# A change to a kernel

A Trainium2 kernel in raw Bass. Each change is traced through the code before it is run; then its result is given, and at the end why.

## The inputs

From the reference program:

~~~python
kernel_name = 'mk_flamingo_gated_d2_seqx_r8_3fdc34'
~~~

The reference program's inputs, by name, type and shape:

~~~text
x: float32 [4, 256, 256]
itok_BxS_13_99985: int32 [4, 256]
ctx_2048: float32 [4, 256, 256]
mask_BxSxS2_ff0: float32 [4, 256, 256]
g_xattn: float32 [2]
g_ffn: float32 [2]
L0_ffn_w_gate: float32 [1024, 256]
L0_ffn_w_up: float32 [1024, 256]
L0_ffn_w_down: float32 [256, 1024]
L1_xattn_wq: float32 [256, 256]
L1_xattn_bq: float32 [256]
L1_xattn_wk: float32 [256, 256]
L1_xattn_bk: float32 [256]
L1_xattn_wv: float32 [256, 256]
L1_xattn_bv: float32 [256]
L1_xattn_wo: float32 [256, 256]
L1_xattn_bo: float32 [256]
L1_ffn_positions: int32 [2, 128]
L1_ffn_ln1_w: float32 [256]
L1_ffn_ln2_w: float32 [256]
L1_ffn_q_w: float32 [3072, 256]
L1_ffn_kv_w: float32 [4160, 256]
L1_ffn_o_w: float32 [256, 2048]
L1_ffn_gate_w: float32 [16, 256]
L1_ffn_w1: float32 [16, 352, 256]
L1_ffn_w2: float32 [16, 256, 176]
L1_ffn_sh_gu_w: float32 [704, 256]
L1_ffn_sh_down_w: float32 [256, 352]
~~~

## The kernel

This version passes the check below. Parts that the changes do not touch are left out, as marked.

~~~python
import concourse.bass as bass
from concourse import mybir
from contextlib import ExitStack
P = 128
B, S, D = 4, 256, 256
T = B * S // P
TB = S // P
C = D // P
E0 = 4
VOCAB = 12500
F0 = 1024
FC = F0 // P
# ... lines 13 to 22 left out
HALF = I1 // 2
# ... lines 24 to 37 left out
def flamingo(nc, x, itok, ctxT, mask, gates, w_gate, w_up, w_down, wq, wkT, wvT, wo, bq, bk, bv, bo,
# ... lines 39 to 42 left out
    with ctx:
# ... lines 44 to 47 left out
        xs = sb("xs", [P, T, D])
# ... lines 49 to 94 left out
        DN_EARLY = 8
        def dn_rows(s):
            e = E1 + s if s < 2 else s - 2
            parts = []
            for half in range(2):
                at, lo = e * I1 + HALF * half, 0
                while lo < HALF:
                    c, p = divmod(at + lo, P)
                    hi = min(HALF, lo + P - p)
                    parts.append((half, lo, hi, p, c))
                    lo = hi
# ... lines 106 to 248 left out
        vec_step, pow_in, pow_out = sem("vec_step"), sem("pow_in"), sem("pow_out")
# ... lines 250 to 270 left out
        e_gu, e_th, e_act, e_at, e_ah, e_al, e_dn, e_yr, e_ys = (
            sem("e_" + n) for n in "gu th act at ah al dn yr ys".split())
# ... lines 273 to 301 left out
        UNITS = ([("S", t, k) for t in range(HEAD) for k in range(2)] + [("R", r, 0) for r in range(BLOCKS)]
# ... lines 303 to 310 left out
        UNITS_N = len(UNITS)
        SUM_OF = {u: u if u[0] == "R" else (u[0], u[1], 1) for u in UNITS}
        S_ORDER = {key: n for n, key in enumerate(key for key in SUMS if key[0] == "S")}
        YIN = [(3, 0, T, 3840), (2, 0, T, 8352), (1, 0, T, 39936), (0, 0, T // 2, 5888), (0, T // 2, T, 10400)]
        def yin(part, t):
            k, lo, hi, at = YIN[part]
            return arm[:, at + D * (t - lo):at + D * (t - lo) + D]
# ... lines 318 to 341 left out
        def _(sp):
# ... lines 343 to 374 left out
            for s in range(EX):
                if s == DN_EARLY:
                    sp.wait_ge(d_a, B * NH)
                for half, lo, hi, p, c in dn_rows(s):
                    sp.dma_start(dn_slot(s + 1)[lo:hi, D * half:D * half + D],
                                 w_moe[p:p + hi - lo, WCH * c + 4 * P:WCH * c + WCH]).then_inc(
# ... lines 381 to 389 left out
            for part, (k, lo, hi, at) in enumerate(YIN):
# ... lines 391 to 393 left out
                rows = ytab[TOPK * P * lo:TOPK * P * hi, :].rearrange("(t p k) n -> p t k n", p=P, k=TOPK)[:, :, k, :]
                sp.dma_start(arm[:, at:at + D * (hi - lo)].rearrange("p (t n) -> p t n", n=D),
                             rows).then_inc(ld_y[part], 16)
# ... lines 397 to 455 left out
        def _(dve):
# ... lines 457 to 494 left out
            def stacked(rows, stage, hi, lo):
                rows = rows.rearrange("p (h d) -> p h d", d=XD)
                s = stage.rearrange("p (h k d) -> p h k d", h=XH, d=XD)
                step(V.tensor_copy(s[:, :, hi, :], rows[:, :, None, :].broadcast_to([P, XH, 2, XD])))
                return V.tensor_tensor(s[:, :, lo, :], rows, s[:, :, 0, :], ALU.subtract)
# ... lines 500 to 697 left out
            def vo_read(key):
# ... lines 699 to 703 left out
                if kind in "TX":
# ... lines 705 to 714 left out
                    hi, lo = (xT2[:, l, :, P * t:P * t + P] for l in range(2))
                    step(V.tensor_scalar(hi, full, XSCALE, None, ALU.mult))
                    V.scalar_tensor_tensor(lo, full, XSCALE, hi, ALU.mult, ALU.subtract).then_inc(d_xT2, 1)
# ... lines 718 to 784 left out
            def split_lo(kind, n):
                hi, lo = split_out(kind, n)
                dve.wait_ge(w_hi, SPLIT[kind, n] + 1)
                V.scalar_tensor_tensor(lo, split_in(kind, n), WSCALE, hi, ALU.mult, ALU.subtract).then_inc(w_lo, 1)
# ... lines 789 to 925 left out
                step(V.tensor_scalar(keep, keep, 0.0, None, ALU.is_lt))
            def e_weights(t):
                r = t % 2
                L = lg[:, r, :, :]
                mx8, pr, keep, w, r1, r2 = (L[:, i, :] for i in range(6))
                step(V.tensor_tensor(w, keep, pr, ALU.mult))
                step(V.tensor_reduce(mx8[:, 9:10], w, AX.X, ALU.add))
                step(V.reciprocal(mx8[:, 10:11], mx8[:, 9:10]))
                run(V.tensor_scalar(wts[:, r, :], w, mx8[:, 10:11], None, ALU.mult))
                if t == 0:
                    dve.wait_ge(pool_made, 11)
                step(V.tensor_copy(kb[:, t, :], keep))
                V.tensor_tensor(kbs[:, t + 1, :], kbs[:, t, :], keep, ALU.add).then_inc(e_w, 1)
                dve.wait_ge(e_w, t + 1)
            V.tensor_copy(trib[:, :], tri[:, :]).then_inc(trib_ready, 1)
            V.tensor_scalar(triu[:, :], tri[:, :], 0.0, None, ALU.is_lt).then_inc(trib_ready, 1)
            G = B * NH
            for i in range(STEPS):
                b, h = divmod(i, NH)
                if 4 <= i < G + 4:
                    d_attn_lo(i - 4)
                if i == 0:
                    d_qk_lo(0)
                    split_lo("v", 0)
                    split_lo("v", 1)
                for key in vo_step(i, False):
                    if key[:2] != ("T", 0):
                        vo_read(key)
                if 1 <= i <= G:
                    d_softmax(i - 1)
                if 1 <= i < G:
                    d_qk_lo(i)
                if i == 6:
                    ln_diagonals()
                for key in vo_step(i, True):
                    vo_read(key)
                if 1 <= i <= G:
                    d_normalise(i - 1)
                if i in SPLIT_AT:
                    split_lo(*SPLIT_AT[i])
                for u in range(TB):
                    before, after = TB * (b - 1) + u, TB * (b + 1) + u
                    if b >= 1 and h in (5, 6):
                        (e_square, e_scale)[h - 5](before)
                    if b + 1 < B and h in (u, 2 + u, 4 + u):
                        (d_stats, d_square, d_scale)[h // 2](after)
                    if b >= 1 and h in (11 + u, 13 + u):
                        (e_route, e_weights)[(h - 11) // 2](before)
                if b >= 1 and h == 4:
                    d_add(b - 1)
            def expert_x_lo(r):
                dve.wait_ge(e_xh, r + 1)
                V.scalar_tensor_tensor(xgT[:, r % XB, 1, :], bank[3 + r % 2][:, 0:D], XSCALE,
                                       xgT[:, r % XB, 0, :], ALU.mult, ALU.subtract).then_inc(e_xl, 1)
            def expert_rows(r):
                dve.wait_ge(ld_x[r % XB], 16 * (r // XB + 1))
                step(V.tensor_tensor_reduce(out=junk[:, :], in0=xg[:, r % XB, D:XROW], in1=hot[:, r, :], scale=1.0,
                                            scalar=0.0, op0=ALU.mult, op1=ALU.add, accum_out=dstf[:, r:r + 1]))
                V.tensor_scalar(dstI[:, r:r + 1], dstf[:, r:r + 1], spare[:, r % XB:r % XB + 1], float(BIG), ALU.min,
                                ALU.add).then_inc(e_dst, 1)
            def expert_act(n):
                g = thE[:, n % 2, :]
                gate, up = bank[n % 3][:, 0:I1], bank[n % 3][:, I1:2 * I1]
                dve.wait_ge(e_th, n + 1)
                step(V.scalar_tensor_tensor(g, g, 1.0, gate, ALU.add, ALU.mult))
                if n >= 2:
                    dve.wait_ge(e_at, n - 1)
                V.scalar_tensor_tensor(actE[:, n % 2, :], g, ASCALE, up, ALU.mult, ALU.mult).then_inc(e_act, 1)
            def expert_a_lo(n):
                dve.wait_ge(e_ah, n + 1)
                V.tensor_tensor(aT[:, n % 2, 1, :], bank[5][0:HALF, 0:D], aT[:, n % 2, 0, :],
                                ALU.subtract).then_inc(e_al, 1)
            def shared_out(n):
                kind, t, k = UNITS[n]
                dve.wait_ge(e_dn, n + 1)
                V.scalar_tensor_tensor(hid[:, t, :], bank[6 + SUM[kind, t] % 2][:, 0:D], YSCALE, hid[:, t, :], ALU.mult,
                                       ALU.add).then_inc(e_ys, 1)
                dve.wait_ge(e_ys, S_ORDER[kind, t] + 1)
                run(V.scalar_tensor_tensor(xs[:, t, :], hid[:, t, :], tg[:, 3:4], xs[:, t, :], ALU.mult, ALU.add))
            def combine(part, t):
# ... lines 1006 to 1012 stand in the diff
            for n in range(UNITS_N + 3):
                for u in range(TB):
                    t = T - TB + u
                    if n in (0, 1):
                        (e_square, e_scale)[n](t)
                    if n in (4, 5):
                        (e_route, e_weights)[n - 4](t)
                for key in LATE_AT.get(n, ()):
                    vo_read(key)
                if 3 <= n and UNITS[n - 3][0] == "S" and UNITS[n - 3][2] == 1:
                    shared_out(n - 3)
                if n + 2 < UNITS_N and UNITS[n + 2][0] == "R":
                    expert_x_lo(UNITS[n + 2][1])
                    expert_rows(UNITS[n + 2][1])
                if 4 + n < EX:
                    split_lo("dn", 4 + n)
                if n < UNITS_N:
# ... lines 1030 to 1037 stand in the diff
            A = nc.scalar
            for dst, src, n in ((ident[:, :], ident_d, "consts"),
                                (gcol[:, :], gates, "gates"), (tok_i[:, :], itok, "tok"),
                                (hid[:, 0:2, :], wq, "wqo"), (hid[:, 2:4, :], wo, "wqo"),
                                (gw[:, :, :], gate_wT, "late"), (bvb[:, :], bv, "biases"),
                                (bqb[:, :], bq, "biases"), (bkb, bk, "biases"), (bob[:, :], bo, "biases"),
                                (ln1_sb[:, :], ln1c, "late"), (ln2_sb[:, :], ln2c, "late")):
                act.dma_start(dst, src).then_inc(ld[n], 16)
            act.wait_ge(ld["gates"], 16)
            A.activation(tg[:, :], gcol[:, :], ACT.Tanh).then_inc(tg_ready, 1)
            def copy(dst, src, s):
                A.copy(dst, src).then_inc(s, 1)
            def a_hT(t):
                act.wait_ge(a_hTp, t + 1)
                if t >= 1:
                    act.wait_ge(a_z, 2 * t)
                copy(hT[:, :, :], bank[misc_bank("Th", t)][:, 0:D], a_hTs)
            def a_tanh(t):
                act.wait_ge(a_zsel, t + 1)
                if t >= 1:
                    act.wait_ge(a_gu, t)
                A.activation(ubuf, zbuf, ACT.Tanh, scale=0.5).then_inc(a_th, 1)
            def a_guT(t):
                act.wait_ge(a_guTp, t + 1)
                if t >= 1:
                    act.wait_ge(a_y, t)
                copy(guT[:, :, :], bank[misc_bank("Tg", t)][:, 0:D], a_guTs)
            def b_xT(t):
                act.wait_ge(b_xqTp, t + 1)
                if t >= 1:
                    act.wait_ge(b_gu, 2 * t)
                copy(qTb[:, 0, :, :], halfs(misc_bank("TxB", t))[:, 0:D], b_xqTs)
            def b_tanh(t, j):
                n = 2 * t + j
                act.wait_ge(b_gu, n + 1)
                act.wait_ge(b_xq, t + 1)
                if n >= 2:
                    act.wait_ge(b_p, n - 1)
                A.activation(thB[:, j, :], bank[0][:, :], ACT.Tanh, scale=cb[:, t, 3:4]).then_inc(b_th, 1)
            def b_qT(t):
                act.wait_ge(b_qTp, t + 1)
                if t >= 1:
                    act.wait_ge(b_d, t)
                copy(qTB, halfs(misc_bank("TqB", t))[:, 0:F0], b_qTs)
            def b_scale(t):
                act.wait_ge(b_cols, t + 1)
                A.activation(pB, pB, ACT.Identity, bias=magic[:, 0:1], scale=cb[:, t, 7:8]).then_inc(b_scaled, 1)
            def c_xT(t):
                act.wait_ge(c_xqTp, t + 1)
                if t >= 1:
                    act.wait_ge(c_qp, t)
                copy(qTb[:, 1, :, :], halfs(misc_bank("TxC", t))[:, 0:D], c_xqTs)
            def c_query_hi(t):
                act.wait_ge(c_qf, t + 1)
                if t == 0:
                    act.wait_ge(stage_zero, 1)
                else:
                    act.wait_ge(c_qTp, t)
                rows = hbuf[:, 2, :].rearrange("p (h d) -> p h d", d=XD)
                s = qstage.rearrange("p (h k d) -> p h k d", h=XH, d=XD)
                copy(s[:, :, 0:2, :], rows[:, :, None, :].broadcast_to([P, XH, 2, XD]), c_qhi)
            def c_qT(t):
                act.wait_ge(c_qTp, t + 1)
                if t >= 2:
                    act.wait_ge(c_s, T * (t - 1))
                copy(qTC[:, t % 2, :, :], bank[misc_bank("TqC", t)][:, :].bitcast(fp16), c_qTs)
            def c_exp(t, k):
                if k % 2 == 0:
                    act.wait_ge(c_nm, XG * t + k // 2 + 1)
                for h in range(2 * k, 2 * k + 2):
                    sc = scores[:, t % 2, h, :]
                    ins = A.activation(sc, sc, ACT.Exp, bias=nmC[:, t % 2, h:h + 1])
                ins.then_inc(c_p, 1)
            def c_pT(t, n):
                act.wait_ge(c_pTp, T * t + n + 1)
                if t >= 1:
                    act.wait_ge(c_pv, XG * (t - 1) + n // 2 + 1)
                copy(probT[:, 2 * n:2 * n + 2, :, :], bank[5][:, :], c_pTs)
            def c_oT_(t):
                act.wait_ge(c_pv, XG * (t + 1))
# ... lines 1118 to 1145 left out
            def split_hi(kind, n):
# ... lines 1147 to 1152 left out
                if kind == "dn":
                    part = "dn0" if n < DN_EARLY else "dn1"
                    act.wait_ge(ld[part], DN_PARTS[part])
# ... lines 1156 to 1309 left out
            for n in range(UNITS_N + 3):
                if n >= 3 and UNITS[n - 3][0] == "R":
                    expert_out(n - 3)
                if n + 2 < UNITS_N and UNITS[n + 2][0] == "R":
# ... lines 1314 to 1316 left out
                if n < UNITS_N:
# ... lines 1318 to 1320 left out
                if 1 <= n <= UNITS_N:
                    expert_a_hi(n - 1)
        @block.tensor
        def _(pe):
# ... lines 1325 to 1763 left out
            for n in range(UNITS_N + 2):
                for key in LATE_AT.get(n, ()):
                    vo_make(key)
                if n + 2 < UNITS_N and UNITS[n + 2][0] == "R":
# ... lines 1768 to 1772 left out
                if n < UNITS_N:
                    expert_gate_up(n, experts.get(n))
                if 1 <= n <= UNITS_N:
# ... lines 1776 to 1846 left out
~~~

## The check

Each version is built for the chip and then run in the instruction-level simulator with its race detector on. The run must end, and the outputs must be finite and agree with the reference within bounds. A version can fail by a data race, a semaphore race, a deadlock, NaN or inf, wrong values, a read of memory that it has not written, or a refusal by the build. The simulator fills memory that was never written with NaN and refuses most reads of bytes that still belong to an earlier tile. The race detector takes semaphore waits and drains, with what follows from them, as order. Queue order serves between TensorE's matmuls and transposes, except in the row-tile case below; on another engine it does not order a compute instruction's write after an earlier compute instruction's read, whatever the distance. It also counts as data races, when nothing orders them, two engines on one PSUM bank and 32-partition quadrant, reads included; two matmuls from different row tiles of one tiling mode into one bank and quadrant; and two Pool instructions in which different Q7 cores both read or both write the same 16 partitions, the cores being counted from each operand's start partition. A wait on an engine's compute instruction covers its earlier compute instructions. Most reads of SBUF or PSUM bytes last written under another tensor's name are refused, padding included.

## Change 1, to the kernel above

~~~diff
--- before.py
+++ after.py
@@ -1006,7 +1006,7 @@
                 k, lo, hi, at = YIN[part]
                 if t == lo:
                     dve.wait_ge(ld_y[part], 16)
-                if t == lo and lo == 0:
+                if t == lo or part == 0 and t % 3 == 0:
                     settle()
                 ins = V.scalar_tensor_tensor(xs[:, t, :], yin(part, t), ws[:, t, k:k + 1], xs[:, t, :], ALU.mult, ALU.add)
                 ins.then_inc(e_out, 1) if k == 0 else run(ins)
@@ -1030,8 +1030,11 @@
                     expert_act(n)
                 if 1 <= n <= UNITS_N:
                     expert_a_lo(n - 1)
+                if n >= UNITS_N:
+                    for t in range(T)[3 * (n - UNITS_N):3 * (n - UNITS_N) + 3]:
+                        combine(0, t)
             for part, (k, lo, hi, at) in enumerate(YIN):
-                for t in range(lo, hi):
+                for t in range(lo, hi) if part else ():
                     combine(part, t)
         @block.scalar
         def _(act):
~~~

### Trace

1. Hunks in order.
   - Hunk 1 changes the settle condition in `combine`, from `t == lo and lo == 0` to `t == lo or part == 0 and t % 3 == 0`. It touches only waits on the DVE queue.
   - Hunk 2 adds, for `n >= UNITS_N`, the calls `combine(0, t)` inside the unit loop. They touch `xs`, `yin(0, t)` in `arm`, `ws[:, t, 3:4]`, `ld_y[0]` and whatever `run` counts.
   - Hunk 2 also empties the later loop for part 0 through `range(lo, hi) if part else ()`.

2. Coverage. T = 4*256/128 = 8. The loop is `range(UNITS_N + 3)`, so n - UNITS_N is 0, 1, 2. The slices of `range(T)` are [0:3] = 0,1,2, then [3:6] = 3,4,5, then [6:9] = 6,7. All eight tiles are met once. YIN[0] is (3, 0, 8, 3840), the same range the old loop walked. Parts 1 to 4 still run over their full ranges, and `ins.then_inc(e_out, 1) if k == 0` belongs to parts 3 and 4 only, so the e_out total stays 8.

3. Does the load get its wait? At n = UNITS_N, t = 0 = lo gives `dve.wait_ge(ld_y[part], 16)`. The SP line is one DMA per part with `.then_inc(ld_y[part], 16)`, each part having its own semaphore. The Trainium skill's DMA page says the full 16 means all data landed, and only one DMA counts here. Tiles 1 to 7 follow on the same queue, behind that wait.

4. Can DVE now block on something that needs DVE's own later work? Behind the wait at n = UNITS_N stand only part 0's own combines, `shared_out(UNITS_N-2)` and `shared_out(UNITS_N-1)`, where they are S units with k = 1, plus parts 1 to 4. `expert_act(UNITS_N-1)` was issued at n = UNITS_N-1, and `expert_a_lo(UNITS_N-1)` stands directly before the new loop in the same trip. `expert_x_lo` and `expert_rows` end at n = UNITS_N-3 at the latest. PE therefore has everything from DVE for the last down product, unless it needs a sum bank freed. Banks are `6 + SUM % 2`, so the last sum reuses the bank of the sum two back. With the last pair being one S tile, the previous S tile, one sum back, ended at unit UNITS_N-3, and its `shared_out` comes earlier in trip UNITS_N; the sum two back ended earlier still. With R units last, ACT's `expert_out` frees the banks. An S unit with k = 1 at UNITS_N-2 holds the other bank from the last unit's sum. No cycle appears.

5. ACT: `expert_a_hi(n - 1)` ends at n = UNITS_N, and `expert_out` serves R units only. The printed part has no need for a later e_ys. SP issues part 0 first in `enumerate(YIN)`, so parts 1 to 4, whose combines come later on DVE, cannot hold it up. The waits in lines 381 to 393, which guard the `arm` region and `ytab`, are left out; a wait there on the final e_ys would deadlock, but no printed line shows one.

6. Accesses to `xs[:, t]` on DVE, where queue order alone is not enough. In trip UNITS_N, any `shared_out` ends in `run(...)` on xs, then `settle()` at t = 0 precedes combines 0,1,2, which write disjoint tiles. Trip UNITS_N+1 settles at t = 3. In trip UNITS_N+2, `shared_out(UNITS_N-1)` may write xs of the last tile (7, say), then t = 6 has 6 % 3 == 0 and settles before combines 6 and 7. Each slice starts at a multiple of 3, so none is missed. The bodies of `run` and `settle` are left out; the old code relied on them for this same pairing across parts.

7. The reverse order: could a combine write xs[t] and a later `shared_out` touch the same tile unsettled? Before its xs write, `shared_out` waits `dve.wait_ge(e_ys, S_ORDER[kind, t] + 1)` on a DVE instruction issued after the combine. A wait on an engine's compute instruction covers its earlier compute instructions, so this closes whatever the unit order is.

8. Later parts. Part 1, t = 0, settles and covers every part 0 write. Parts 2 and 3 settle at t = 0 likewise. Part 4, t = 4, now settles too; its tiles were last written in part 2, already settled at part 3. The extra wait targets increments already issued, so it cannot hang.

9. Other operands. `ws` column 3 is read only after ld_y[0]; its writer is in left-out lines. The added code writes no PSUM and nothing new in `arm`. The operands are the same SBUF fp views with a [P,1] scalar as before. Addition order into xs may differ from before only by fp32 rounding. The loop variable `t` shadows nothing read afterwards; `combine` takes it as an argument.

10. Weighing. Coverage, ordering on xs and the load wait all close. The riskiest new access is combine(0, 7) after the last shared_out in trip UNITS_N+2, closed by the settle at t = 6. What remains is the earlier blocking on ld_y[0] against unseen SP waits. The forecast is a pass.

Verdict before the run: it passes the check (chance of passing: 85 in 100).

### Result

The version passed the check.

## Why change 1 passed

A near version failed with a data race:

~~~text
RaceCondition: Single-core race (core 0)
READ(xs) without proper synchronization with prior op WRITE(xs) which is DVE instruction #2278, but this READ is only synchronized with DVE instructions through #2277.
Prior Instruction I-5431 : DVE TensorScalarPtr wait:S[e_ys]>=8 out=[dt.float32@xs_set+1792:[[2048, 128], [1, 256]]] in=[dt.float32@hid_set+1792:[[2048, 128], [1, 256]], dt.float32@tg_set+3:[[4, 128], [1, 1]], dt.float32@xs_set+1792:[[2048, 128], [1, 256]]] op0=AluOpType.mult reverse0=False op1=AluOpType.add reverse1=False apply_transpose=False is_tensor_scalar_addr=False is_scalar_tensor_tensor=True is_tensor_tensor_scan=False negate_second_output=False  update:S[vec_step]++1
[cut]
~~~

From that version to this one:

~~~diff
--- before.py
+++ after.py
@@ -1007,5 +1007,5 @@
                 if t == lo:
                     dve.wait_ge(ld_y[part], 16)
-                if t == lo and lo == 0:
+                if t == lo or part == 0 and t % 3 == 0:
                     settle()
                 ins = V.scalar_tensor_tensor(xs[:, t, :], yin(part, t), ws[:, t, k:k + 1], xs[:, t, :], ALU.mult, ALU.add)
~~~

The risk is a combine that reads `xs` of a tile just after `shared_out` wrote it. Both are DVE instructions, and queue order does not make a read after a write safe. The Trainium skill's VectorE page says the same: its DRAIN does not make a same-engine read-after-write safe.

The new loop spreads part 0 over three trips: tiles 0–2, 3–5 and 6–7. `shared_out(n - 3)` still runs in those trips, and its last call can come in trip `UNITS_N + 2`. `if t == lo or part == 0 and t % 3 == 0:` calls `settle()` at t = 0, 3 and 6, the first combine of each trip and after that trip's `shared_out`.

The near version has `if t == lo and lo == 0:`, so part 0 settles only at t = 0. Its message names a write at `xs_set+1792`, tile 7 (1792 / 256), with `wait:S[e_ys]>=8` and `update:S[vec_step]++1`. That is the `run(...)` at the end of `shared_out` for tile 7. The read is ordered only through #2277, likely the `hid` update that the `e_ys` wait covers, and the write is #2278. The reader is cut off in the message; it is likely `combine(0, 7)`. The settle at t = 6 stands between them here. The bodies of `settle` and `run` are not printed.

On a chip. No chip run of this version is shown, and a pass in the simulator leaves that open.

The trace in hindsight. The forecast was right. Step 6 decided it: each slice starts at a multiple of 3, and "t = 6 has 6 % 3 == 0 and settles before combines 6 and 7". The near version's tile 7 race confirms that this settle is needed. Step 4's account of the sum banks ("With the last pair being one S tile") rested on the left-out unit order. Step 5 left open the SP waits before the `arm` loads, and step 8's "cannot hang" rested on the unprinted `settle`; the pass settles for the simulator that neither blocks. Step 9 left the writer of `ws` to unseen lines, and the pass closes that too.

To carry over. When a read-modify-write loop on DVE is split over trips in which another DVE instruction still writes the same buffer, check that a completion wait or an explicit drain stands between each such write and the loop's first read of the tile it wrote, since one wait at the loop's start covers only earlier writes.
